# A change to a kernel

A Trainium2 kernel in raw Bass. Each change is traced through the code before it is run; then its result is given, and at the end why.

## The inputs

From the reference program:

~~~python
kernel_name = 'mk_prb_d1_jaxref_r4_af325e'
_drawn_inputs = setup_inputs
def setup_inputs(seed: int=0):
    np.random.seed(seed)
    _w = jnp.asarray
    def _L0_attn_setup():
        import jax, jax.numpy as jnp
        import numpy as np
        B, T, C = (4, 1024, 256)
        H = 16
        D = C // H
        W_SCALE = 0.02
        key = jax.random.key(seed)
        ks = jax.random.split(key, 9)
        inp = {'x': jax.random.normal(ks[0], (B, T, C), dtype=jnp.float32)}
        for i, nm in enumerate(['q', 'k', 'v', 'o']):
            inp[f'W{nm}'] = jax.random.normal(ks[1 + i], (C, C), dtype=jnp.float32) * W_SCALE
            inp[f'b{nm}'] = jnp.zeros((C,), dtype=jnp.float32)
        return inp
    _L0_attn_in = _L0_attn_setup()
    def _L0_ffn_setup():
        import jax, jax.numpy as jnp
        import numpy as np
        TOP_K = 2
        key = jax.random.key(seed)
        k1, k2, k3, k4 = jax.random.split(key, 4)
        B, T, D, F, E = (2, 256, 256, 512, 8)
        x = jax.random.normal(k1, (B, T, D), dtype=jnp.float32)
        Wg = jax.random.normal(k2, (D, E), dtype=jnp.float32) * 0.02
        W1 = jax.random.normal(k3, (E, D, F), dtype=jnp.float32) * 0.02
        W2 = jax.random.normal(k4, (E, F, D), dtype=jnp.float32) * 0.02
        return {'x': x, 'Wg': Wg, 'W1': W1, 'W2': W2}
    _L0_ffn_in = _L0_ffn_setup()
    _d = {'L0_attn_x': _L0_attn_in['x'], 'L0_attn_Wq': _L0_attn_in['Wq'], 'L0_attn_bq': _L0_attn_in['bq'], 'L0_attn_Wk': _L0_attn_in['Wk'], 'L0_attn_bk': _L0_attn_in['bk'], 'L0_attn_Wv': _L0_attn_in['Wv'], 'L0_attn_bv': _L0_attn_in['bv'], 'L0_attn_Wo': _L0_attn_in['Wo'], 'L0_attn_bo': _L0_attn_in['bo'], 'L0_ffn_Wg': _L0_ffn_in['Wg'], 'L0_ffn_W1': _L0_ffn_in['W1'], 'L0_ffn_W2': _L0_ffn_in['W2']}
    _x0 = _d['L0_attn_x']
    _d['L0_attn_x'] = jax.random.normal(jax.random.fold_in(jax.random.key(seed), 1), (4, 2048, 256), dtype=_x0.dtype)
    del _x0
    return _d
def setup_inputs(seed=0):
    import zlib
    import numpy as np
    out = dict(_drawn_inputs(seed))
    spreads = {'L0_attn_bq': (0.0, 2.0),
     'L0_attn_bk': (0.0, 2.0),
     'L0_attn_bv': (0.0, 0.1),
     'L0_attn_bo': (0.0, 0.1)}
    factors = {'L0_attn_Wq': 33.694, 'L0_attn_Wk': 23.467, 'L0_attn_Wv': 8.0}
    for name, (base, spread) in spreads.items():
        noise = np.random.default_rng([zlib.crc32(name.encode()), seed]).standard_normal(out[name].shape)
        drawn = base * np.exp(spread * noise) if base else spread * noise
        out[name] = jnp.asarray(drawn.astype(out[name].dtype))
    for name, factor in factors.items():
        out[name] = (out[name] * factor).astype(out[name].dtype)
    return out
~~~

## The kernel

This version passes the check below. Parts that the changes do not touch are left out, as marked.

~~~python
from contextlib import ExitStack
import concourse.bass as bass
from concourse import mybir
ALU = mybir.AluOpType
ACT = mybir.ActivationFunctionType
AX = mybir.AxisListType
F32 = mybir.dt.float32
F32R = mybir.dt.float32r
BF16 = mybir.dt.bfloat16
I32 = mybir.dt.int32
U32 = mybir.dt.uint32
P = 128
# ... lines 13 to 18 left out
BLOCK = 256
SUB = BLOCK // P
# ... lines 21 to 25 left out
QRING = 7
KRING = 3
XR = 3
TAIL = 10
FRONT_UNIT = 4
# ... lines 31 to 36 stand in the diff
    E, _, F = w1.shape
    HALVES = C // P
    D = C // HEADS
    GROUPS = B * T // GT
    GB = T // GT
    NT = GB * TILES
    TT = GROUPS * TILES
    UNITS = TT // UT
    FC = F // P
    FU = FC // 2
    PAIRS = CHOICES * B * T
    BLOCKS = (PAIRS - E) // BLOCK + E
    FRONT = BLOCK
    REGION = FRONT + B * T
# ... lines 51 to 54 left out
    assert E == TOP and FC == 4 and NT == 2 * UT and 4 * CHUNKS == TT and BLOCKS % STEP == STEP - 1
# ... lines 56 to 64 left out
    def broadcast(v):
        return v.rearrange("(a n) -> a n", a=1).to_broadcast([P, v.shape[0]])
    pairs_dram = nc.dram_tensor("rows_by_expert", (E * REGION, ROW), F32, kind="Internal").ap()
    ctx = ExitStack()
    with ctx:
        def sb(stack, name, shape, dt=F32):
            return stack.enter_context(nc.sbuf_tensor(name, shape, dt))
        def pb(stack, name, shape, dt=F32):
            return stack.enter_context(nc.psum_tensor(name, shape, dt))
        def sem(name):
            return ctx.enter_context(nc.semaphore(name))
        ident = sb(ctx, "ident", [P, P])
        w2s = sb(ctx, "w2s", [P, 2, E, FC, C], F32R)
        expert_of = sb(ctx, "expert_of", [P, BLOCKS], I32)
        row_of = sb(ctx, "row_of", [P, BLOCKS], I32)
        landed_by = sb(ctx, "landed_by", [P, BLOCKS], I32)
        done_rows = sb(ctx, "done_rows", [P, BLOCKS])
# ... lines 82 to 87 left out
        ones_all = sb(c, "ones_all", [P, P], F32R)
# ... lines 89 to 95 left out
        kvm = sb(c, "kvm", [P, HALVES, P])
        ms = sb(c, "ms", [P, 2, HALVES, C], F32R)
        chosen = sb(c, "chosen", [P, CHOICES, UT, E], BF16)
        either = sb(c, "either", [P, UT + 1, E], BF16)
        slot_base = sb(c, "slot_base", [P, E])
# ... lines 101 to 107 stand in the diff
        qs_last = sb(table, "qs_last", [P, 2, HALVES, GT], F32R)
        weighed_late = sb(table, "weighed_late", [P, TILES, C])
        pairs_f = sb(table, "pairs_f", [P, E])
        pairs_i = sb(table, "pairs_i", [P, E], I32)
        blocks_i = sb(table, "blocks_i", [P, E], I32)
        blocks_f = sb(table, "blocks_f", [P, E])
# ... lines 114 to 128 stand in the diff
        wkq = sb(a, "wkq", [P, 2, HALVES, KG + C], F32R)
        minus_half = sb(a, "minus_half", [P, TILES])
        xt = sb(a, "xt", [P, 2, TILES, C])
        stats = sb(a, "stats", [P, 2, TILES, 6])
        moments = sb(a, "moments", [P, 2, TILES, 2])
# ... lines 134 to 149 left out
        before = sb(a, "before", [P, P], BF16)
# ... lines 151 to 155 left out
        order = sb(a, "order", [P, SUB])
# ... lines 157 to 161 left out
        hts = sb(f, "hts", [P, 2, 2, FC, BLOCK], F32R)
        w1b = sb(f, "w1b", [P, 2, FU, HALVES, 2, BLOCK], F32R)
        w1raw = sb(f, "w1raw", [P, 2, HALVES, F])
        xg = sb(f, "xg", [P, 2, SUB, ROW])
        xgs = sb(f, "xgs", [P, 2, 2, HALVES, BLOCK], F32R)
# ... lines 167 to 182 left out
            with ExitStack() as stack:
                return [pb(stack, *s) for s in shapes]
        ps_t, ps_g, ps_kq, ps_o, ps_m = psums(
            ("ps_t", [P, HALVES, GT]), ("ps_g", [P, HALVES, GT]), ("ps_kq", [P, 2, GT]),
            ("ps_o", [P, 2, C]), ("ps_m", [P, GT]))
# ... lines 188 to 193 stand in the diff
        proj_raw, biases_in, late_raw, proj_summed, bias_made, proj_made, proj_hi, proj_split = (
            sem(n) for n in ("proj_raw", "biases_in", "late_raw", "proj_summed", "bias_made", "proj_made", "proj_hi",
                             "proj_split"))
        bo_in, bo_hi, bo_lo, bo_moved = sem("bo_in"), sem("bo_hi"), sem("bo_lo"), sem("bo_moved")
        ffn_raw, ffn_hi, ffn_split = [sem("ffn_raw0"), sem("ffn_raw1")], sem("ffn_hi"), sem("ffn_split")
        x_in = [sem("x_in0"), sem("x_in1")]
        stats_ready, moments_ready, mean_ready, var_ready, rstd_ready, shift_ready = (
            sem(n) for n in ("stats_ready", "moments_ready", "mean_ready", "var_ready", "rstd_ready", "shift_ready"))
        xn_ready, xn_turned, xn_hi, xn_split = sem("xn_ready"), sem("xn_turned"), sem("xn_hi"), sem("xn_split")
        zk_ready, kneg_ready, kpos_ready = sem("zk_ready"), sem("kneg_ready"), sem("kpos_ready")
        z_ready, negative_ready, positive_ready, exp_ready, kq_ready, logits_copied, kx_used = (
            sem(n) for n in ("z_ready", "negative_ready", "positive_ready", "exp_ready", "kq_ready", "logits_copied", "kx_used"))
        g_copied, kb_made, g_turned, gt_copied, kv_ready, ksum_copied, kv_biased, kv_masked, m_ready, m_hi, m_split = (
            sem(n) for n in ("g_copied", "kb_made", "g_turned", "gt_copied", "kv_ready", "ksum_copied", "kv_biased",
                             "kv_masked", "m_ready", "m_hi", "m_split"))
        q_weighed, den_summed, den_clipped, den_inverted, q_scaled, q_turned, q_hi, q_split, o_ready, o_added = (
            sem(n) for n in ("q_weighed", "den_summed", "den_clipped", "den_inverted", "q_scaled", "q_turned", "q_hi",
                             "q_split", "o_ready", "o_added"))
        xr_in, out_stored = [sem(f"xr_in{k}") for k in range(XR)], [sem(f"out_stored{k}") for k in range(XR)]
        late_in, late_weighed = [sem(f"late_in{k}") for k in range(LATE)], sem("late_weighed")
        top_found, top_apart, top_exp, top_at, at_copied, den_made, chosen_ready, either_ready = (
            sem(n) for n in ("top_found", "top_apart", "top_exp", "top_at", "at_copied", "den_made", "chosen_ready",
                             "either_ready"))
        share_ready, weights_made, combine_written, token_written = (
            sem(n) for n in ("share_ready", "weights_made", "combine_written", "token_written"))
        rank_ready, slot_made, base_moved, slot_picked, slot_summed, slots_ready, front_counted, front_made, front_summed, fronts_ready = (
            sem(n) for n in ("rank_ready", "slot_made", "base_moved", "slot_picked", "slot_summed", "slots_ready",
# ... lines 221 to 227 stand in the diff
        factor_ready, token_ready = sem("factor_ready"), sem("token_ready")
        h_ready, h_hi, h_split = sem("h_ready"), sem("h_hi"), sem("h_split")
        y_ready, y_scaled, added = sem("y_ready"), sem("y_scaled"), [sem("added0"), sem("added1")]
        pool_passed = sem("pool_passed")
# ... lines 232 to 239 left out
        def blocks(eng, body):
            body(0, STEP, False)
            body(1, STEP, False)
            with eng.Fori(2, BLOCKS // STEP) as p:
                body(p, STEP, False)
            body(BLOCKS // STEP, BLOCKS % STEP, True)
        SLOTS = TT + NT + 17
        CONSTS, ROUTE_CONSTS = 5, 14
        ADDS = 16 * SUB
# ... lines 249 to 254 left out
        def attention(x, what, after=0):
# ... lines 256 to 273 left out
        def a_ended(eng):
            eng.wait_ge(kx_used, TT)
            eng.wait_ge(kq_ready, TT)
            eng.wait_ge(logits_copied, TT)
# ... lines 278 to 313 left out
        def _(sp):
# ... lines 315 to 321 left out
            sp.dma_start(bo_raw[:, :], bo.rearrange("(a n) -> a n", a=1).to_broadcast([2, C])).then_inc(bo_in, 16)
# ... lines 323 to 387 left out
            for k, s in enumerate(added):
                sp.wait_ge(s, ADDS * ((BLOCKS - k + 1) // 2))
        @block.gpsimd
        def _(pool):
            pool.memset(ident[:, :], 0.0).then_inc(built, 1)
# ... lines 393 to 400 left out
            def inverse_deviation(n):
# ... lines 402 to 404 left out
                pool.tensor_scalar(var_eps[:, :], moments[:, k, :, 1], EPS, None, ALU.add).then_inc(var_ready, 1)
                wait(pool, shift_ready, n)
                pool.tensor_scalar(minus_mean[:, :], moments[:, k, :, 0], -1.0, None, ALU.mult).then_inc(mean_ready, 1)
# ... lines 408 to 412 left out
                pool.tensor_tensor(shift[:, k], minus_mean[:, :], rstd[:, k], ALU.mult).then_inc(shift_ready, 1)
# ... lines 414 to 416 left out
            pool.affine_select(out=by_head, in_=by_head, compare_op=ALU.is_ge, fill=0.0, base=0,
                               pattern=[[-D, P // D], [0, D]], channel_multiplier=1).then_inc(built2, 1)
            pool.memset(ones_all[:, :].bitcast(F32), 1.0).then_inc(route_consts, 1)
            inverse_deviation(1)
            pool.wait_ge(built2, 1)
            pool.affine_select(out=by_head, in_=by_head, compare_op=ALU.is_ge, fill=0.0, base=D - 1,
                               pattern=[[D, P // D], [0, D]], channel_multiplier=-1).then_inc(route_consts, 1)
            def count(tensor, pattern, s, base=0, channel=0):
                pool.iota(tensor, pattern=pattern, base=base, channel_multiplier=channel,
                          allow_small_or_imprecise_dtypes=True).then_inc(s, 1)
            pool.memset(xa[:, :, :, ONE:ONE + 1].rearrange("p k t a -> p (k t) a"), 1.0).then_inc(route_consts, 1)
            pool.memset(before[:, :], 1.0).then_inc(built, 1)
            pool.memset(ones[:, :], 1.0).then_inc(route_consts, 1)
            pool.memset(either[:, UT], 0.0).then_inc(route_consts, 1)
            pool.memset(expert_before[:, :, :], 1.0).then_inc(built, 1)
            pool.wait_ge(built, 4)
            pool.affine_select(out=before[:, :], in_=before[:, :], compare_op=ALU.is_gt, fill=0.0, base=0,
                               pattern=[[1, P]], channel_multiplier=-1).then_inc(route_consts, 1)
            pool.affine_select(out=expert_before[:, :, :], in_=expert_before[:, :, :], compare_op=ALU.is_gt, fill=0.0,
                               base=0, pattern=[[1, E], [-1, E]], channel_multiplier=0).then_inc(route_consts, 1)
            count(expert_iota[:, :], [[1, E]], route_consts)
            count(region_base[:, :], [[REGION, E]], route_consts, FRONT)
# ... lines 439 to 445 stand in the diff
            def name_tokens(w):
                if w >= UNIT_RING:
                    unit_sent(pool, w - UNIT_RING)
                pool.iota(unit_rows(w)[:, :, TOKEN].rearrange("p (g t) -> p g t", t=TILES), pattern=[[GT, 2], [1, TILES]],
                          base=2 * GT * w, channel_multiplier=TILES, allow_small_or_imprecise_dtypes=True).then_inc(token_written, 1)
            def send_list(w):
                return [(slot_u[:, w % 2, c, t:t + 1], t) for t in range(SUB if w == FRONT_UNIT else 0, UT) for c in range(CHOICES)]
            def send(w, part, parts):
# ... lines 454 to 460 left out
                for index, t in todo[part * size:(part + 1) * size]:
                    pool.indirect_dma_start(pairs_dram, bass.IndirectOffsetOnAxis(ap=index, axis=0),
                                            xa[:, (2 * w + t // TILES) % XRING, t % TILES, :], None
                                            ).then_inc(sent[w % UNIT_RING], 16)
            def send_pads(k):
                t, e = divmod(k, E)
                pool.wait_ge(fronts_ready, 1)
                pool.indirect_dma_start(pairs_dram, bass.IndirectOffsetOnAxis(ap=front_u[:, t, e:e + 1], axis=0),
# ... lines 469 to 482 left out
            pool.wait_ge(table_ready, 4)
            pool.wait_ge(ksum_copied, B)
            pool.wait_ge(kq_ready, TT)
            for g in range(POOL_WEIGHS, GROUPS):
                pool.wait_ge(den_summed, g)
                pool.tensor_tensor(weighed_late[:, :, :], query_rows(g), ksum[:, :].unsqueeze(1).to_broadcast([P, TILES, C]),
                                   ALU.mult).then_inc(late_weighed, 1)
            for k, s in enumerate(out_stored):
                pool.wait_ge(s, 16 * len(range(k, 2 * GROUPS, XR)))
            pool.wait_ge(table_ready, 4)
            def step(p, count, last):
                for k in range(count):
                    b = STEP * p + k
                    if isinstance(b, int) and b <= 2:
                        wait(pool, added[(b + 1) % 2], ADDS * min(b, 1))
# ... lines 498 to 500 left out
                    wait(pool, added[k % 2], ADDS * (2 * p + k // 2))
# ... lines 502 to 504 left out
                    for s in range(SUB):
                        pool.indirect_dma_start(out_tokens, bass.IndirectOffsetOnAxis(ap=token_u[:, k, s:s + 1], axis=0),
                                                ys[:, k, s], None, compute_op=ALU.add).then_inc(added[k % 2], 16)
            blocks(pool, step)
        @block.scalar
        def _(act):
# ... lines 511 to 526 left out
            def key_parts(i):
                act.wait_ge(zk_ready, i + 1)
                wait(act, kx_used, i - KRING + 1)
                nc.scalar.activation(key_row(i), ps_k[:, 0:C], ACT.Relu, scale=-1.0).then_inc(kneg_ready, 1)
                wait(act, kq_ready, i - 1)
                nc.scalar.activation(positive[:, i % 2, 0], ps_k[:, 0:C], ACT.Relu).then_inc(kpos_ready, 1)
# ... lines 533 to 538 left out
            def copy_logits(i):
                w = i // UT
                wait(act, top_at, UT * (w - 1))
                nc.scalar.copy(logits[:, w % 2, i % UT], ps_k[:, C:KG]).then_inc(logits_copied, 1)
            def exponential(i):
                act.wait_ge(kneg_ready, i + 1)
# ... lines 545 to 563 left out
            def leading_q(g):
                wait(act, o_ready, 2 * (g if g <= TAIL else g - 1))
                if g > TAIL:
                    act.wait_ge(z_ready, TT)
# ... lines 568 to 583 left out
            def load_first(b):
# ... lines 585 to 587 left out
                act.dma_start(xg[:, b], pairs_dram[bass.ds(r, BLOCK), :].rearrange("(p s) c -> p s c", s=SUB)).then_inc(xg_in[b], 16)
            for at in range(SLOTS):
# ... lines 590 to 592 left out
                if at == FIRST_LOADS:
                    act.wait_ge(table_ready, 4)
# ... lines 595 to 662 left out
        def _(dve):
# ... lines 664 to 717 left out
            def weights(w):
                dve.wait_ge(top_exp, w + 1)
                wait(dve, share_ready, 2 * w)
                nc.vector.tensor_scalar(gden[:, :], gexp[:, :], 1.0, None, ALU.add).then_inc(den_made, 1)
# ... lines 722 to 725 left out
                nc.vector.tensor_tensor(share[:, 1], share[:, 0], gexp[:, :], ALU.mult).then_inc(share_ready, 1)
                dve.wait_ge(share_ready, 2 * w + 2)
                wait(dve, slot_summed, w)
                for c in range(CHOICES):
                    nc.vector.tensor_tensor(weight[:, c], chosen[:, c], over_experts(share[:, c]), ALU.mult).then_inc(weights_made, 1)
# ... lines 731 to 735 left out
            def slots(w):
# ... lines 737 to 740 left out
                nc.vector.tensor_tensor(slot_if[:, :, :], ps_rank[:, 0:UT],
                                        slot_base[:, :].unsqueeze(1).to_broadcast([P, UT, E]), ALU.add).then_inc(slot_made, 1)
                if front:
                    nc.vector.tensor_tensor(front_past[:, :], slot_base[:, :], region_base[:, :], ALU.subtract).then_inc(front_counted, 1)
                    dve.wait_ge(front_counted, 1)
                    nc.vector.tensor_tensor(front_f[:, :, :], order[:, :].unsqueeze(2).to_broadcast([P, SUB, E]),
                                            front_past[:, :].unsqueeze(1).to_broadcast([P, SUB, E]), ALU.add).then_inc(front_counted, 1)
                dve.wait_ge(slot_made, w + 1)
                nc.vector.tensor_tensor(slot_base[:, :], slot_base[:, :], ps_rank[:, UT], ALU.add).then_inc(base_moved, 1)
                dve.wait_ge(combine_written, w + 1)
                wait(dve, slot_summed, w)
                for c in range(CHOICES):
                    nc.vector.tensor_tensor(slot_of[:, c], chosen[:, c], slot_if[:, :, :], ALU.mult).then_inc(slot_picked, 1)
                if front:
                    dve.wait_ge(front_counted, 2)
                    nc.vector.scalar_tensor_tensor(out=front_f[:, :, :], in0=either[:, 0:SUB], scalar=-1.0, in1=front_f[:, :, :],
                                                   op0=ALU.add, op1=ALU.mult).then_inc(front_made, 1)
                dve.wait_ge(slot_picked, CHOICES * (w + 1))
                wait(dve, slots_ready, w)
                nc.vector.tensor_reduce(out=slot_f[:, :, :], in_=slot_of[:, :, :, :], axis=AX.X, op=ALU.add).then_inc(slot_summed, 1)
                if front:
                    dve.wait_ge(front_made, 1)
                    nc.vector.tensor_tensor(front_f[:, :, :], front_f[:, :, :], slot_if[:, 0:SUB], ALU.add).then_inc(front_summed, 1)
# ... lines 764 to 770 left out
            def copy_sums(s):
# ... lines 772 to 776 left out
                nc.vector.tensor_copy(kb[:, :, :], gs[:, :, C:C + 1].to_broadcast([P, HALVES, P])).then_inc(kb_made, 1)
            def mask_kv(s):
# ... lines 779 to 783 left out
                for h in range(HALVES):
                    cols = slice(h * P, (h + 1) * P)
                    nc.vector.scalar_tensor_tensor(out=kvm[:, h], in0=ksum[:, cols], scalar=bv_c[:, h:h + 1], in1=ps_m[:, cols],
                                                   op0=ALU.mult, op1=ALU.add).then_inc(kv_biased, 1)
                dve.wait_ge(kv_biased, HALVES * (s + 1))
                nc.vector.tensor_tensor(kvm[:, :, :], kvm[:, :, :], head_mask[:, :].unsqueeze(1).to_broadcast([P, HALVES, P]),
                                        ALU.mult).then_inc(kv_masked, 1)
            def rest_of_m(s):
                dve.wait_ge(m_hi, s + 1)
                nc.vector.tensor_tensor(ms[:, LO], ps_m[:, :].rearrange("p (h n) -> p h n", h=HALVES), ms[:, HI].bitcast(F32),
                                        ALU.subtract).then_inc(m_split, 1)
            def weigh(g):
# ... lines 796 to 801 left out
                if g < POOL_WEIGHS:
                    nc.vector.tensor_tensor(by_ksum[:, :, :], query_rows(g), ksum[:, :].unsqueeze(1).to_broadcast([P, TILES, C]),
                                            ALU.mult).then_inc(q_weighed, 1)
# ... lines 805 to 808 left out
                nc.vector.tensor_reduce(out=den[:, :, :], in_=by_ksum[:, :, :].rearrange("p t (h d) -> p t h d", d=D),
                                        axis=AX.X, op=ALU.add).then_inc(den_summed, 1)
# ... lines 811 to 816 left out
            def scale(g):
                dve.wait_ge(den_inverted, g + 1)
                by_dim = query_rows(g).rearrange("p t (h d) -> p t h d", d=D)
                nc.vector.tensor_tensor(by_dim, by_dim, inv[:, :, :].unsqueeze(3).to_broadcast([P, TILES, HEADS, D]),
                                        ALU.mult).then_inc(q_scaled, 1)
# ... lines 822 to 827 left out
            def add_attention(g, pair):
# ... lines 829 to 835 left out
                nc.vector.tensor_tensor(part, out_bank(g, pair), part, ALU.add).then_inc(o_added, 1)
# ... lines 837 to 844 left out
            nc.vector.scalar_tensor_tensor(out=bias_left[:, 0:KG], in0=bias_row[:, 0:KG], scalar=1.0 / C, in1=ps_k[:, 0:KG],
                                           op0=ALU.mult, op1=ALU.subtract).then_inc(bias_made, 1)
            nc.vector.scalar_tensor_tensor(out=bias_left[:, KG:KG + C], in0=bias_row[:, KG:KG + C], scalar=1.0 / C,
                                           in1=ps_q[:, 0:C], op0=ALU.mult, op1=ALU.subtract).then_inc(bias_made, 1)
            dve.wait_ge(bias_made, 2)
            nc.vector.tensor_tensor(staged, staged, bias_left.unsqueeze(1).to_broadcast([P, HALVES, KG + C]),
                                    ALU.add).then_inc(proj_made, 1)
            rest_of_xn(0)
            dve.wait_ge(proj_hi, 1)
            nc.vector.tensor_tensor(wkq[:, LO], staged, wkq[:, HI].bitcast(F32), ALU.subtract).then_inc(proj_split, 1)
            dve.wait_ge(bo_hi, 1)
            nc.vector.tensor_tensor(bo_low[:, :], bo_raw[:, :], bo_both[0:2, :].bitcast(F32), ALU.subtract).then_inc(bo_lo, 1)
            tile_stats(2, range(TILES))
            tile_moments(2)
            def tables():
                steps = [0]
                def then(ins):
                    ins.then_inc(t_step, 1)
                    steps[0] += 1
                    return steps[0]
                dve.wait_ge(base_moved, UNITS)
                dve.wait_ge(z_ready, TT)
                nc_v = nc.vector
                counted = then(nc_v.tensor_tensor(pairs_f[:, :], slot_base[:, :], region_base[:, :], ALU.subtract))
                dve.wait_ge(t_step, counted)
                done = then(nc_v.tensor_scalar(pairs_i[:, :], pairs_f[:, :], float(BLOCK - 1), None, ALU.add))
                then(nc_v.tensor_copy(steps_of[:, 1, 0:1], pairs_f[:, 0:1]))
                then(nc_v.memset(steps_of[:, 0, 0:1], 0.0))
                then(nc_v.tensor_tensor(steps_of[:, 1, 1:E], pairs_f[:, 1:E], pairs_f[:, 0:E - 1], ALU.subtract))
                dve.wait_ge(t_step, done)
                done = then(nc_v.tensor_scalar(blocks_i[:, :], pairs_i[:, :], 8, None, ALU.logical_shift_right))
                dve.wait_ge(t_step, done)
                done = then(nc_v.tensor_copy(blocks_f[:, :], blocks_i[:, :]))
                dve.wait_ge(t_step, done)
                done = then(nc_v.tensor_tensor(blocks_of_before[:, :, :], expert_before[:, :, :],
                                               blocks_f[:, :].unsqueeze(1).to_broadcast([P, E, E]), ALU.mult))
                then(nc_v.tensor_copy(steps_of[:, 0, 1:E], blocks_f[:, 0:E - 1]))
# ... lines 882 to 917 stand in the diff
                w, u = unit(at)
                last_unit = w == UNITS - 1
                if at >= TT:
                    continue
                g = attention(at, REST)
# ... lines 923 to 961 left out
            def rest_of_xg(b, k):
                dve.wait_ge(xg_hi, b + 1)
                nc.vector.tensor_tensor(xgs[:, k % 2, LO], ps_x[:, k % 2], xgs[:, k % 2, HI].bitcast(F32), ALU.subtract
                                        ).then_inc(xg_split, 1)
            def rest_of_w1(b, k, u):
                dve.wait_ge(w1_hi, FU * b + u + 1)
                nc.vector.tensor_tensor(w1b[:, k % 2, u, :, LO], w1raw[:, k % 2, :, u * BLOCK:(u + 1) * BLOCK],
                                        w1b[:, k % 2, u, :, HI].bitcast(F32), ALU.subtract).then_inc(w1_split, 1)
            for at in range(TT, SLOTS):
                s, v = sequence_end(at)
                last, past = UNITS - 1, at - TT
                if past == 0:
                    key_query(TT - 1)
# ... lines 975 to 977 left out
                if past == 1:
# ... lines 979 to 984 left out
                if past == 2:
# ... lines 986 to 991 left out
                    invert(g)
                    scale(g)
                g = attention(at, ADD, 1)
                if g is not None:
# ... lines 996 to 1001 stand in the diff
                if g is not None:
                    weigh(g)
                if at == FIRST_TURN - 1:
                    for u in range(FU):
# ... lines 1006 to 1010 left out
            dve.wait_ge(table_ready, 4)
            attention_ended(dve)
            def prepare(b, k, p):
                e = dve.value_load(expert_of[0:1, bass.ds(b, 1)], min_val=0, max_val=E - 1)
                if not (isinstance(b, int) and b < STEP):
                    dve.wait_ge(y_scaled, SUB * (b - STEP + 1))
                    dve.wait_ge(added[k % 2], ADDS * (2 * p + k // 2 - 1))
                dve.wait_ge(xg_hi, b + 1)
                nc.vector.scalar_tensor_tensor(out=factor[:, k], in0=block_row[:, :], scalar=done_rows[:, bass.ds(b, 1)],
                                               in1=xg[:, k % 2, :, bass.ds(e + COMBINE, 1)].rearrange("p s a -> p (s a)"),
                                               op0=ALU.is_ge, op1=ALU.mult).then_inc(factor_ready, 1)
                nc.vector.tensor_copy(token_u[:, k], xg[:, k % 2, :, TOKEN]).then_inc(token_ready, 1)
            def rest_of_h(b, k, u):
                dve.wait_ge(h_hi, FU * b + u + 1)
                nc.vector.scalar_tensor_tensor(out=hts[:, k % 2, LO, 2 * u:2 * u + 2], in0=ps_h[:, k % 2, u], scalar=0.0,
                                               in1=hts[:, k % 2, HI, 2 * u:2 * u + 2].bitcast(F32),
                                               op0=ALU.max, op1=ALU.subtract).then_inc(h_split, 1)
            prepare(0, 0, 0)
            def step(p, count, last):
                for k in range(count):
                    b = STEP * p + k
                    more, first = not (last and k == count - 1), isinstance(p, int) and b == 0
# ... lines 1033 to 1044 left out
        def _(pe):
# ... lines 1046 to 1064 left out
            def keys_and_queries(i):
                wait(pe, kneg_ready, i)
                wait(pe, kpos_ready, i)
                wait(pe, logits_copied, i)
                project(i, ps_k[:, 0:KG], slice(0, KG)).then_inc(zk_ready, 1)
# ... lines 1070 to 1072 left out
            def sums(i):
# ... lines 1074 to 1076 left out
                if i == 0:
                    pe.wait_ge(route_consts, ROUTE_CONSTS)
# ... lines 1079 to 1108 left out
            def ranks(w):
                pe.wait_ge(route_consts, ROUTE_CONSTS)
# ... lines 1111 to 1117 left out
                for t in range(UT):
                    ins = nc.tensor.matmul(ps_rank[:, t + 1:UT + 1], ones[:, :],
                                           either[:, t].unsqueeze(1).to_broadcast([P, UT - t, E]),
                                           start=False, stop=t == UT - 1)
                ins.then_inc(rank_ready, 1)
            def turn_queries(g, at):
# ... lines 1124 to 1126 left out
                for h in range(HALVES):
                    for t in range(TILES):
                        ins = nc.tensor.transpose(ps_t[:, h, t * P:(t + 1) * P], query_rows(g)[:, t, h * P:(h + 1) * P], ident[:, :])
                    ins.then_inc(q_turned, 1)
            def output_projection(g, pair):
# ... lines 1132 to 1138 left out
                elif g == TAIL:
                    pe.wait_ge(positive_ready, TT)
                    pe.wait_ge(negative_ready, TT)
                else:
                    pe.wait_ge(o_added, 2 * g)
                bank, parts = out_bank(g, pair), query_parts(g)
                nc.tensor.matmul(bank, ones_all[:, :], bo_both[:, :].unsqueeze(1).to_broadcast([P, 2, C]), start=True, stop=False)
                for a_ in range(2):
                    cols = slice((2 * pair + a_) * P, (2 * pair + a_ + 1) * P)
                    for h in range(HALVES):
# ... lines 1149 to 1154 stand in the diff
                wait(pe, xg_split, b - 1)
                if isinstance(b, int):
                    pe.wait_ge(xg_in[k % 2], 16 * (b // 2 + 1))
                else:
                    pe.wait_ge(xg_in[k % 2], 16 * (2 * p + k // 2 + 1))
                for s in range(SUB):
                    for h in range(HALVES):
                        ins = nc.tensor.transpose(ps_x[:, k % 2, h, s * P:(s + 1) * P], xg[:, k % 2, s, h * P:(h + 1) * P], ident[:, :])
# ... lines 1163 to 1165 left out
            for ps, cols in ((ps_k[:, 0:KG], slice(0, KG)), (ps_q[:, 0:C], slice(KG, KG + C))):
# ... lines 1167 to 1169 left out
            turn(0)
            pe.wait_ge(proj_split, 1)
            for at in range(SLOTS):
                n, t = at // TILES, at % TILES
                s, v = sequence_end(at)
# ... lines 1175 to 1180 stand in the diff
                    if t == 0:
                        pe.wait_ge(xn_split, HALVES * (n + 1))
                    keys_and_queries(at)
                    if t == 0 and n + 1 < GROUPS:
                        turn(n + 1)
# ... lines 1186 to 1200 left out
                if LAG <= at < TT:
                    sums(at - LAG)
            pe.wait_ge(table_ready, 4)
# ... lines 1204 to 1215 left out
            def expert(b):
                return pe.value_load(expert_of[0:1, bass.ds(b, 1)], min_val=0, max_val=E - 1)
# ... lines 1218 to 1225 left out
            def step(p, count, last):
                for k in range(count):
# ... lines 1228 to 1234 left out
                    if not earlier:
                        attention_ended(pe)
                        pe.wait_ge(logits_copied, TT)
                        pe.wait_ge(kq_ready, TT)
# ... lines 1239 to 1262 left out
    args.append(nc.dram_tensor("out_0", x.shape, F32, kind="ExternalOutput").ap())
# ... lines 1264 to 1266 left out
~~~

## The check

Each version is built for the chip and then run in the instruction-level simulator with its race detector on. The run must end, and the outputs must be finite and agree with the reference within bounds. A version can fail by a data race, a semaphore race, a deadlock, NaN or inf, wrong values, a read of memory that it has not written, or a refusal by the build. The simulator fills memory that was never written with NaN and refuses most reads of bytes that still belong to an earlier tile. The race detector takes semaphore waits and drains, with what follows from them, as order. Queue order serves between TensorE's matmuls and transposes, except in the row-tile case below; on another engine it does not order a compute instruction's write after an earlier compute instruction's read, whatever the distance. It also counts as data races, when nothing orders them, two engines on one PSUM bank and 32-partition quadrant, reads included; two matmuls from different row tiles of one tiling mode into one bank and quadrant; and two Pool instructions in which different Q7 cores both read or both write the same 16 partitions, the cores being counted from each operand's start partition. A wait on an engine's compute instruction covers its earlier compute instructions. Most reads of SBUF or PSUM bytes last written under another tensor's name are refused, padding included.

## Change 1, to the kernel above

~~~diff
--- before.py
+++ after.py
@@ -31,6 +31,8 @@
 LATE = 4
 POOL_WEIGHS = 14
 HI, LO = 0, 1
+FIGURES = 4
+BEYOND = float(1 << 20)
 PASSES = ((HI, HI), (HI, LO), (LO, HI))
 def block_kernel(nc, x, wq, bq, wk, bk, wv, bv, wo, bo, wg, w1, w2, out):
     B, T, C = x.shape
@@ -101,7 +103,7 @@
         landed_base = sb(c, "landed_base", [P, BLOCKS - 1])
         region_base = sb(c, "region_base", [P, E])
         expert_before = sb(c, "expert_before", [P, E, E])
-        block_iota = sb(c, "block_iota", [P, BLOCKS])
+        block_of = sb(c, "block_of", [P, 1])
         weighed = sb(c, "weighed", [P, TILES, C])
         qs = sb(c, "qs", [P, 2, HALVES, GT], F32R)
         table = ExitStack()
@@ -114,15 +116,17 @@
         blocks_of_before = sb(table, "blocks_of_before", [P, E, E])
         start_block = sb(table, "start_block", [P, E])
         steps_of = sb(table, "steps_of", [P, 2, E])
-        apart = sb(table, "apart", [P, BLOCKS])
-        begun = sb(table, "begun", [P, BLOCKS, E])
-        begun_at = sb(table, "begun_at", [P, 2, BLOCKS, E])
-        expert_f = sb(table, "expert_f", [P, BLOCKS])
-        at_f = sb(table, "at_f", [P, 2, BLOCKS])
-        wanted = sb(table, "wanted", [P, BLOCKS])
-        window = sb(table, "window", [P, BLOCKS])
-        last_window = sb(table, "last_window", [P, BLOCKS])
-        row_f = sb(table, "row_f", [P, BLOCKS])
+        begun = sb(table, "begun", [P, E])
+        begun_at = sb(table, "begun_at", [P, 2, E])
+        at_f = sb(table, "at_f", [P, 2])
+        blocks_at_i = sb(table, "blocks_at_i", [P, 1], I32)
+        blocks_at_k = sb(table, "blocks_at_k", [P, 1], I32)
+        (expert_f, wanted, last_window, row_f, is_first, middle, blocks_at, window, close_by, is_spare, is_next_spare, covered,
+         first_covered) = (sb(table, n, [P, 1]) for n in (
+             "expert_f", "wanted", "last_window", "row_f", "is_first", "middle", "blocks_at", "window", "close_by", "is_spare",
+             "is_next_spare", "covered", "first_covered"))
+        figures = sb(table, "figures", [P, FIGURES])
+        placed = sb(table, "placed", [P, FIGURES, BLOCKS])
         table.close()
         a = ExitStack()
         xns = sb(a, "xns", [P, 2, 2, HALVES, GT], F32R)
@@ -188,6 +192,7 @@
         ps_x, ps_h, ps_y = psums(
             ("ps_x", [P, 2, HALVES, BLOCK]), ("ps_h", [P, 2, FU, 2, BLOCK]), ("ps_y", [P, 2, SUB, C]))
         ps_k, ps_q = ps_kq[:, 0], ps_kq[:, 1]
+        ps_figures = ps_k[:, 0:FIGURES * BLOCKS].rearrange("p (f b) -> p f b", b=BLOCKS)
         ps_rank = ps_m[:, 0:(UT + 1) * E].rearrange("p (t e) -> p t e", e=E)
         built, built2, consts_ready, route_consts, table_consts = (
             sem(n) for n in ("built", "built2", "consts_ready", "route_consts", "table_consts"))
@@ -221,7 +226,8 @@
                              "front_counted", "front_made", "front_summed", "fronts_ready"))
         sent = [sem(f"sent{k}") for k in range(XRING // 2)]
         pads_sent = sem("pads_sent")
-        t_step, table_ready = sem("t_step"), sem("table_ready")
+        t_step, figures_placed, figures_spread, table_ready = (
+            sem(n) for n in ("t_step", "figures_placed", "figures_spread", "table_ready"))
         w1_in, xg_in = [sem("w1_in0"), sem("w1_in1")], [sem("xg_in0"), sem("xg_in1")]
         w1_hi, w1_split = sem("w1_hi"), sem("w1_split")
         xg_turned, xg_hi, xg_split = sem("xg_turned"), sem("xg_hi"), sem("xg_split")
@@ -439,7 +445,7 @@
             count(slot_base[:, :], [[REGION, E]], route_consts, FRONT)
             count(order[:, :], [[P, SUB]], route_consts, 1, 1)
             count(block_row[:, :], [[1, SUB]], route_consts, 0, SUB)
-            count(block_iota[:, :], [[1, BLOCKS]], route_consts)
+            count(block_of[:, :], [[0, 1]], route_consts, 0, 1)
             count(landed_base[:, :].rearrange("p (j k) -> p j k", k=2), [[ADDS, (BLOCKS - 1) // 2], [0, 2]], route_consts)
             inverse_deviation(2)
             pool.wait_ge(route_consts, ROUTE_CONSTS)
@@ -882,36 +888,58 @@
                 dve.wait_ge(t_step, done)
                 done = then(nc_v.tensor_reduce(out=start_block[:, :], in_=blocks_of_before[:, :, :], axis=AX.X, op=ALU.add))
                 dve.wait_ge(t_step, done)
-                done = then(nc_v.tensor_tensor(begun[:, :, :], block_iota[:, :].unsqueeze(2).to_broadcast([P, BLOCKS, E]),
-                                               start_block[:, :].unsqueeze(1).to_broadcast([P, BLOCKS, E]), ALU.is_ge))
+                done = then(nc_v.tensor_tensor(begun[:, :], block_of[:, :].to_broadcast([P, E]), start_block[:, :], ALU.is_ge))
                 dve.wait_ge(t_step, done)
-                for v in range(2):
-                    done = then(nc_v.tensor_tensor(begun_at[:, v], begun[:, :, :],
-                                                   steps_of[:, v].unsqueeze(1).to_broadcast([P, BLOCKS, E]), ALU.mult))
-                at_expert = then(nc_v.tensor_reduce(out=expert_f[:, :], in_=begun[:, :, :], axis=AX.X, op=ALU.add))
+                done = then(nc_v.tensor_tensor(begun_at[:, :, :], begun[:, :].unsqueeze(1).to_broadcast([P, 2, E]), steps_of[:, :, :],
+                                               ALU.mult))
+                at_expert = then(nc_v.tensor_reduce(out=expert_f[:, :], in_=begun[:, :], axis=AX.X, op=ALU.add))
                 dve.wait_ge(t_step, done)
-                done = then(nc_v.tensor_reduce(out=at_f[:, :, :], in_=begun_at[:, :, :, :], axis=AX.X, op=ALU.add))
+                done = then(nc_v.tensor_reduce(out=at_f[:, :], in_=begun_at[:, :, :], axis=AX.X, op=ALU.add))
+                begun_by, rows_at = at_f[:, 0:1], at_f[:, 1:2]
                 dve.wait_ge(t_step, at_expert)
-                nc_v.tensor_scalar(expert_of[:, :], expert_f[:, :], -1.0, None, ALU.add).then_inc(table_ready, 1)
-                then(nc_v.tensor_tensor(apart[:, 1:BLOCKS], expert_f[:, 1:BLOCKS], expert_f[:, 0:BLOCKS - 1], ALU.not_equal))
-                in_region = then(nc_v.tensor_scalar(row_f[:, :], expert_f[:, :], float(REGION), float(FRONT - REGION),
-                                                    ALU.mult, ALU.add))
+                then(nc_v.tensor_scalar(figures[:, 0:1], expert_f[:, :], -1.0, None, ALU.add))
+                then(nc_v.tensor_scalar(row_f[:, :], expert_f[:, :], float(REGION), float(FRONT - REGION), ALU.mult, ALU.add))
                 dve.wait_ge(t_step, done)
-                then(nc_v.tensor_tensor(wanted[:, :], block_iota[:, :], at_f[:, 0], ALU.subtract))
-                done = then(nc_v.tensor_scalar(last_window[:, :], at_f[:, 1], -float(BLOCK), None, ALU.add))
+                at_count = then(nc_v.tensor_scalar(blocks_at_i[:, :], rows_at, float(BLOCK - 1), None, ALU.add))
+                at_wanted = then(nc_v.tensor_tensor(wanted[:, :], block_of[:, :], begun_by, ALU.subtract))
+                then(nc_v.tensor_scalar(last_window[:, :], rows_at, -float(BLOCK), None, ALU.add))
+                dve.wait_ge(t_step, at_count)
+                at_count = then(nc_v.tensor_scalar(blocks_at_k[:, :], blocks_at_i[:, :], 8, None, ALU.logical_shift_right))
+                dve.wait_ge(t_step, at_wanted)
+                then(nc_v.tensor_scalar(is_first[:, :], wanted[:, :], 0.0, None, ALU.is_equal))
+                at_middle = then(nc_v.tensor_scalar(middle[:, :], wanted[:, :], float(BLOCK), -float(BLOCK), ALU.mult, ALU.add))
+                dve.wait_ge(t_step, at_count)
+                at_count = then(nc_v.tensor_copy(blocks_at[:, :], blocks_at_k[:, :]))
+                dve.wait_ge(t_step, at_middle)
+                at_window = then(nc_v.scalar_tensor_tensor(out=window[:, :], in0=is_first[:, :], scalar=BEYOND, in1=middle[:, :],
+                                                           op0=ALU.mult, op1=ALU.add))
+                then(nc_v.scalar_tensor_tensor(out=close_by[:, :], in0=last_window[:, :], scalar=float(BLOCK), in1=is_first[:, :],
+                                               op0=ALU.is_le, op1=ALU.max))
+                dve.wait_ge(t_step, at_count)
+                then(nc_v.tensor_tensor(is_spare[:, :], wanted[:, :], blocks_at[:, :], ALU.is_ge))
+                then(nc_v.tensor_tensor(is_next_spare[:, :], wanted[:, :], blocks_at[:, :], ALU.is_equal))
+                at_covered = then(nc_v.scalar_tensor_tensor(out=covered[:, :], in0=blocks_at[:, :], scalar=float(BLOCK), in1=rows_at,
+                                                            op0=ALU.mult, op1=ALU.subtract))
+                dve.wait_ge(t_step, at_window)
+                at_window = then(nc_v.tensor_tensor(window[:, :], window[:, :], last_window[:, :], ALU.min))
+                dve.wait_ge(t_step, at_covered)
+                at_covered = then(nc_v.tensor_tensor(first_covered[:, :], covered[:, :], is_first[:, :], ALU.mult))
+                then(nc_v.tensor_tensor(figures[:, 3:4], close_by[:, :], is_next_spare[:, :], ALU.max))
+                dve.wait_ge(t_step, at_window)
+                then(nc_v.tensor_tensor(figures[:, 1:2], window[:, :], row_f[:, :], ALU.add))
+                dve.wait_ge(t_step, at_covered)
+                done = then(nc_v.scalar_tensor_tensor(out=figures[:, 2:3], in0=is_spare[:, :], scalar=float(BLOCK),
+                                                      in1=first_covered[:, :], op0=ALU.mult, op1=ALU.max))
                 dve.wait_ge(t_step, done)
-                done = then(nc_v.scalar_tensor_tensor(out=window[:, :], in0=wanted[:, :], scalar=float(BLOCK),
-                                                      in1=last_window[:, :], op0=ALU.mult, op1=ALU.min))
-                dve.wait_ge(t_step, max(done, in_region))
-                nc_v.tensor_tensor(row_of[:, :], row_f[:, :], window[:, :], ALU.add).then_inc(table_ready, 1)
-                nc_v.scalar_tensor_tensor(out=done_rows[:, :], in0=wanted[:, :], scalar=float(BLOCK), in1=window[:, :],
-                                          op0=ALU.mult, op1=ALU.subtract).then_inc(table_ready, 1)
-                dve.wait_ge(table_ready, 3)
-                done = then(nc_v.scalar_tensor_tensor(out=apart[:, 1:BLOCKS], in0=done_rows[:, 1:BLOCKS], scalar=1.0,
-                                                      in1=apart[:, 1:BLOCKS], op0=ALU.is_ge, op1=ALU.max))
-                dve.wait_ge(t_step, done)
-                nc_v.scalar_tensor_tensor(out=landed_by[:, 1:BLOCKS], in0=apart[:, 1:BLOCKS], scalar=float(ADDS),
-                                          in1=landed_base[:, :], op0=ALU.mult, op1=ALU.add).then_inc(table_ready, 1)
+                nc_v.tensor_tensor(placed[:, :, :], ident[:, 0:BLOCKS].unsqueeze(1).to_broadcast([P, FIGURES, BLOCKS]),
+                                   figures[:, :].unsqueeze(2).to_broadcast([P, FIGURES, BLOCKS]), ALU.mult).then_inc(figures_placed, 1)
+            def write_tables():
+                dve.wait_ge(figures_spread, 1)
+                nc.vector.tensor_copy(expert_of[:, :], ps_figures[:, 0]).then_inc(table_ready, 1)
+                nc.vector.tensor_copy(row_of[:, :], ps_figures[:, 1]).then_inc(table_ready, 1)
+                nc.vector.tensor_copy(done_rows[:, :], ps_figures[:, 2]).then_inc(table_ready, 1)
+                nc.vector.scalar_tensor_tensor(out=landed_by[:, 1:BLOCKS], in0=ps_figures[:, 3, 1:BLOCKS], scalar=float(ADDS),
+                                               in1=landed_base[:, :], op0=ALU.mult, op1=ALU.add).then_inc(table_ready, 1)
             for at in range(SLOTS):
                 n, t = at // TILES, at % TILES
                 s, v = sequence_end(at)
@@ -996,6 +1024,8 @@
                     add_attention(g, 1)
                 if past == 1:
                     tables()
+                if past == 4:
+                    write_tables()
                 if v == 13 and s == B - 1:
                     rest_of_m(s)
                 g = attention(at, WEIGH)
@@ -1149,6 +1179,13 @@
                         ins = product(bank[:, a_], lambda j: parts[:, j, h, cols], lambda j: ms[:, j, h],
                                       False, a_ == 1 and h == HALVES - 1)
                 ins.then_inc(o_ready, 1)
+            def spread_figures():
+                pe.wait_ge(logits_copied, TT)
+                pe.wait_ge(kneg_ready, TT)
+                pe.wait_ge(kpos_ready, TT)
+                pe.wait_ge(figures_placed, 1)
+                nc.tensor.matmul(ps_k[:, 0:FIGURES * BLOCKS], ones_all[:, :].bitcast(F32), placed[:, :, :].rearrange("p f b -> p (f b)"),
+                                 start=True, stop=True).then_inc(figures_spread, 1)
             def turn_gathered(b, k, p):
                 if isinstance(b, int) and b == 0:
                     pe.wait_ge(q_split, HALVES * GROUPS)
@@ -1175,6 +1212,8 @@
                 w, u = unit(at)
                 if at >= TT and at - LAG < TT:
                     sums(at - LAG)
+                if at == TT + 2:
+                    spread_figures()
                 if at in (FIRST_TURN, FIRST_TURN + 2):
                     turn_gathered((at - FIRST_TURN) // 2, (at - FIRST_TURN) // 2, 0)
                 if at < TT:
~~~

### Trace

1. The hunks, in order.
 - Two constants are added: `FIGURES = 4` and `BEYOND` = 1048576.
 - `block_iota` [P, BLOCKS] becomes `block_of` [P, 1].
 - The `table` stack loses its [P, BLOCKS]-sized temporaries and gains [P, 1] ones, plus `figures` and `placed`.
 - `ps_figures` is a view of `ps_k`.
 - Semaphores `figures_placed` and `figures_spread` are added.
 - The iota now counts partitions.
 - `tables()` works with one block per partition and uses a new window order. `write_tables()` fills the four tables, called at `past == 4`.
 - PE gains `spread_figures`, called at `at == TT + 2`.

2. Sizes. B*T = 8192, and NT = 2*UT with 4*CHUNKS == TT fits GT = 512. That gives GROUPS 16, TT 64, UT 8 and UNITS 8. PAIRS = 16384, so BLOCKS = 16376//256 + 8 = 71. `placed` has 4*71 = 284 columns, 1136 bytes, which is inside one 2 KiB bank. 71 partitions fit in 128, and `ident[:, 0:BLOCKS]` is in range.

3. Is `block_of` right? `count(block_of[:, :], [[0, 1]], route_consts, 0, 1)` gives base 0 and channel 1, so partition p holds p. It still makes one increment of `route_consts`, so ROUTE_CONSTS = 14 stands.

4. Does the spread give exact figures? `placed[p, f, b]` = ident[p, b]*figures[p, f]. The matmul with `ones_all` viewed as F32 sums over p and leaves figures[b, f] on all partitions. Only one term is non-zero. Partitions 71 to 127 hold finite numbers multiplied by zero. The largest row is below 8*8448 = 67584. Writing fp32 into PSUM from TensorE, and reading it from VectorE into I32 or F32 SBUF, are legal uses.

5. Are the small DVE steps ordered? `t_step` counts in issue order, and a wait covers earlier instructions. `window` waits `at_middle`, which covers `is_first` and `last_window`. `is_spare` waits `at_count`. `figures[:, 3:4]` waits `at_covered`, which covers `close_by` and `is_next_spare`. `figures[:, 1:2]` waits the second `at_window`. `placed` waits `done`, the last count, so all four columns are written. No gap is found.

6. PSUM bank of `ps_k`: can the matmul meet ACT's reads? `spread_figures` waits `logits_copied`, `kneg_ready` and `kpos_ready` at TT, which are the three printed readers. The tail output projection waits `positive_ready` and `negative_ready`, the query side. The definition of `out_bank` is left out. DVE's reads wait `figures_spread`, and PE's later work waits `table_ready, 4`, which is raised only by those reads. The bank is covered as far as printed.

7. SBUF overlay. `qs_last` and `weighed_late` keep their places ahead of the changed temporaries. The old ones took about 9 KiB (`begun` 2272, `begun_at` 4544, eight more of 284 or 568). The new ones take under 2 KiB, so the reach into the `a` stack shrinks. `tables()` still waits `z_ready, TT`. The new PE read of `placed` is before `figures_spread`, hence before `table_ready` 4, on which the first xg loads wait.

8. Deadlock? PE at slot 66 waits `figures_placed`, which DVE raises at slot 65 after `base_moved, UNITS`. The slot of the last `ranks` on PE is left out. DVE had to receive it by slot 65 already. Pool holds its `late_weighed` work for groups 14 and 15 behind `table_ready, 4`, now raised at slot 68. Those groups need the last sequence's sums, and `rest_of_m` for that sequence comes at v == 13, so a need before slot 68 is not indicated. No cycle is shown.

9. New window order, with an expert of n rows and k = ceil(n/256) blocks. Block wanted = 0 gets min(BEYOND - 256, n - 256) = n - 256. Wanted 1 to k-1 get 0, 256, up to (k-2)*256. Rows covered twice number 256k - n, and `first_covered` masks exactly those in the first block. For n = 2000, k = 8: the first block starts at 1744, the middles end at 1792, and 48 rows are masked, which is right. For n < 256 the negative start reaches the front, and its 256 - n rows are masked. A spare has `done_rows` 256, so every factor is 0. The values hold.

10. Which neighbours need the add of b-1 to have landed? Pool always waits `added[k % 2]` for b-2. `landed_by` adds ADDS to `landed_base` where figure 3 is 1, and so reaches b-1; where it is 0 it reaches only b-3. A new expert has `is_first`. Wanted 1 overlaps the first block only if n < 512, which `last_window <= 256` covers. Middles are disjoint. The first spare, wanted == k, starts at n - 256 and overlaps the last middle, which `is_next_spare` covers.

11. And the second spare, wanted == k+1? Its middle is 256k >= n, so the minimum is again n - 256: the same rows, and therefore the same `TOKEN`s. `is_next_spare` uses `ALU.is_equal`, giving 0. `close_by` is 0 when n > 512. Figure 3 is 0, so b does not wait for b-1. Before the change, `done_rows >= 1` made every such block wait.

12. Does another line order them? `prepare` waits for b-2 only, and `y_scaled` follows compute, not the adds of b-1. `prepare` copies tokens unconditionally, so a spare still issues `indirect_dma_start(out_tokens, ..., compute_op=ALU.add)`. The Trainium skill's DMA page says two DMAs on one queue are not ordered, and that an accumulate reads its destination and writes it later with nothing holding the bytes. Two accumulates to the same output rows are therefore unordered.

13. Do two spares occur? 16384 is 64*256, so the used blocks number 64 plus the total slack over 256. Eight random remainders give about 3 to 5, leaving 2 to 4 spares out of 71; fewer than two is unlikely. The last expert would also need more than 512 rows, and its mean is 2048.

14. Values survive, since both spares add zero and the last real add, at b-2 or earlier, has landed. So wrong values are not expected. What remains is overlapping accumulating writes in DRAM with no wait between them. The forecast is a data race between the adds of consecutive spare blocks. The doubt is whether the detector compares accumulating indirect writes row by row. If it lets them by, the riskiest other access is the matmul into `ps_k`, closed by the waits in `spread_figures`.

Verdict before the run: it fails with a data race (chance of passing: 42 in 100).

### Result

The version failed with a data race.

~~~text
RaceCondition: Single-core race (core 0)
READ(out_0) without proper synchronization with prior op WRITE(out_0) that updates added0 to 1104, but this READ only waited on added0 >= 1088. Both are SDMA packets (numbered per (queue, engine) ring, over the whole run, in the order their producers registered them): prior is packet #276 on SWDGE queue 0 (qPoolDynamic) engine 0; current is packet #278 on SWDGE queue 0 (qPoolDynamic) engine 0: same ring (engine 0), but no packet from #276 up to (not including) #278 carries DMB, and a bit on the later packet itself orders nothing before it. Remedy: DMB on the earlier packet (or one between them [cut]
Prior Instruction I-1690 :  PL DMACopy out=[dt.float32@out_0_set:[[256, 8192], [1, 256]]] in=[dt.float32@ys_set:[[2048, 128], [1, 256]], dt.uint32@token_u_set:[[8, 128], [1, 1]], R[Pool_last_index_1688]] queue=qPoolDynamic mode=Copy oob_is_err=True cce_op=AluOpType.add single_packet=False ant_dge_precooked=False  update:S[added0]+=16
Current Instruction I-1710 :  PL DMACopy out=[dt.float32@out_0_set:[[256, 8192], [1, 256]]] in=[dt.float32@ys_set+512:[[2048, 128], [1, 256]], dt.uint32@token_u_set+2:[[8, 128], [1, 1]], R[Pool_last_index_1708]] queue=qPoolDynamic mode=Copy oob_is_err=True cce_op=AluOpType.add single_packet=False ant_dge_precooked=False  update:S[added1]+=16
~~~

## Trying a fix

Step 11 found it. I-1690 raising `added0` to 1104 is block 68's first add; I-1710 is block 69's. Its `landed_by` of 1088 is 34*32, ending at block 66: figure 3 was 0. `is_next_spare` must cover every spare, at its `ALU.is_equal`.

~~~diff
--- before.py
+++ after.py
@@ -918,5 +918,5 @@
                 dve.wait_ge(t_step, at_count)
                 then(nc_v.tensor_tensor(is_spare[:, :], wanted[:, :], blocks_at[:, :], ALU.is_ge))
-                then(nc_v.tensor_tensor(is_next_spare[:, :], wanted[:, :], blocks_at[:, :], ALU.is_equal))
+                then(nc_v.tensor_tensor(is_next_spare[:, :], wanted[:, :], blocks_at[:, :], ALU.is_ge))
                 at_covered = then(nc_v.scalar_tensor_tensor(out=covered[:, :], in0=blocks_at[:, :], scalar=float(BLOCK), in1=rows_at,
                                                             op0=ALU.mult, op1=ALU.subtract))
~~~

With `ALU.is_ge` each spare has figure 3 at 1, so block 69 waits for `added0` at 1120, both adds of block 68, and block 70, if spare, waits for `added1` at 1120. Both counts are reached by earlier blocks, so no deadlock arises. No space or increment count changes. The run had already come to block 69; what remains is block 70, the closing waits and the output comparison, whose arithmetic step 9 supports. Chance of passing: 90 in 100.

The patched version passed the check.

The run confirms that the last spares and the closing waits pass; the patched version was not run on a chip. For the check the patch cures the fault: each spare asks for the adds of b-1, as before the change. Given up is only the overlap of adds between spares. `is_next_spare` now holds the same as `is_spare`, so one of the two could go. The lines in which Pool waits by `landed_by` are left out, so the waits of 1088 and 1120 for block 69 are read from how `landed_by` is filled; the message and the pass fit them.

## Why change 1 failed

The rule is the detector's, and the DMA page agrees: an accumulate that reads `out_0` must be ordered after an earlier add to the same rows, here by a wait for that add's semaphore; ring order does not serve.

The earlier kernel clamped the spares alike, but `done_rows` ≥ 1 raised `apart` for each, adding ADDS to the wait.

By the code a chip's values should survive (not run): spares have factor 0, and the real adds have landed.

On a chip. Only the checker objects to this; by the code and the pages no harm to the result on a chip follows (not run).

The trace in hindsight. The forecast was right, by the right cause: steps 11 and 12 decided it.

Step 7 is false in "eight more of 284 or 568": there are seven (six of 284 bytes, one of 568).

Step 12 is false in "`prepare` waits for b-2 only": its `ADDS * (2 * p + k // 2 - 1)` is 1056 for block 69, which is odd blocks up to 65, so b-4. The wait for b-2 is Pool's, as step 10 says.

Step 13's spare count was a guess. The result fits 68 as the first of three.

Step 14's doubt is settled: the detector does report overlapping accumulating indirect writes. Step 6 is too broad in "PE's later work waits `table_ready, 4`": that wait stands after the slot loop, so it does not hold PE's work in the slots that follow `spread_figures`. Steps 6 and 8 leaned on left-out lines (`out_bank`, the slot of `ranks`). The pass of the patched version fits their conclusions.

To carry over. When a change narrows the condition under which a wait is made, list every index the old condition covered, padding blocks past the first included, and check whether one that loses the wait accumulates into rows of an earlier accumulating DMA that no other wait orders before it.
